# A change to a kernel

A Trainium2 kernel in raw Bass. Each change is traced through the code before it is run; then its result is given, and at the end why.

## The inputs

From the reference program:

~~~python
kernel_name = 'mk_adj_resnorm_d4_adj_r2_2a14a9'
~~~

The reference program's inputs, by name, type and shape:

~~~text
x: float32 [16, 512, 64]
adj: float32 [16, 512, 512]
nodemask: bool [16, 512]
L0_gnn_W1: float32 [64, 128]
L0_gnn_b1: float32 [128]
L0_gnn_W2: float32 [128, 64]
L0_gnn_b2: float32 [64]
L1_gnn_kernel: float32 [64, 64]
L2_gnn_gamma: float32 [64]
L2_gnn_beta: float32 [64]
L2_gnn_W: float32 [64, 64]
L2_gnn_b: float32 [64]
L3_gnn_W1: float32 [64, 64]
L3_gnn_b1: float32 [64]
L3_gnn_W2: float32 [64, 64]
L3_gnn_b2: float32 [64]
L3_gnn_W_ih: float32 [192, 64]
L3_gnn_b_ih: float32 [192]
L3_gnn_W_hh: float32 [192, 64]
L3_gnn_b_hh: float32 [192]
~~~

## The kernel

This version passes the check below. Parts that the changes do not touch are left out, as marked.

~~~python
from contextlib import ExitStack
import concourse.bass as bass
from concourse import mybir
ALU = mybir.AluOpType
ACT = mybir.ActivationFunctionType
DT = mybir.dt
F32, F16, BF16, U16, I16, I32, U8 = DT.float32, DT.float16, DT.bfloat16, DT.uint16, DT.int16, DT.int32, DT.uint8
B, N, C, H = 16, 512, 64, 128
P = 128
NT = N // P
PAIRS = B // 2
G = 16
# ... lines 13 to 18 left out
EPS = 1e-5
SLOTS = 4
# ... lines 21 to 34 left out
ROW_GROUP = (1, 1, 3, 3, 0, 0, 2, 2)
# ... lines 36 to 40 left out
def fields(t):
    at, views = 0, {}
# ... lines 43 to 71 left out
def hold(eng, sem, value, passed):
    eng.wait_ge(sem, value)
    eng.sem_inc(passed, 1)
def half(g, h):
    return [(q, g * SLOTS + q, g) for q in range(h * SLOTS // 2, (h + 1) * SLOTS // 2)]
# ... lines 77 to 89 left out
def build(nc, x_in, adj_in, mask_in, w0a, b0a, w0b, b0b, k1, gamma, beta, w2, b2,
          w3a, b3a, w3b, b3b, w_ih, b_ih, w_hh, b_hh, out):
    ctx = ExitStack()
    with ctx:
        def sb(name, shape, dt):
            return ctx.enter_context(nc.sbuf_tensor(name, shape, dt))
        def sem(name):
            return ctx.enter_context(nc.semaphore(name))
        parts_d = nc.dram_tensor("parts_d", [2, B, C, N], F16, kind="Internal").ap()
        adjt_d = nc.dram_tensor("adjt_d", [B, P, NT, N], BF16, kind="Internal").ap()
        xt_d = nc.dram_tensor("xt_d", [B, C, N], F32, kind="Internal").ap()
        consts_d = nc.dram_tensor("consts_d", [P, CONSTS], F32, kind="Internal").ap()
        x_all = sb("x_all", [P, NT, B, C], F32)
        ident = sb("ident", [P, P], F32)
# ... lines 104 to 108 left out
        stage_w = sb("stage_w", [P, 5, C], F32)
        ones_row = sb("ones_row", [1, P], F32)
# ... lines 111 to 114 left out
        b0b_s = sb("b0b_s", [1, C], F32)
        k1_s = sb("k1_s", [C, C], F32)
# ... lines 117 to 131 stand in the diff
            rows = [bank_ctx.enter_context(nc.psum_tensor(f"rows{i}", [P, 512], F32)) for i in range(2)]
            found_bank = bank_ctx.enter_context(nc.psum_tensor("found_bank", [P, 512], F32))
        ring = [ring_pair[:, i, :] for i in range(2)]
# ... lines 135 to 141 stand in the diff
                return sort_ctx.enter_context(nc.sbuf_tensor(name, shape, dt))
            keys = [ss(f"keys{n}", [P, PAIRS, N], F32) for n in range(2)]
            parts = ss("parts", [P, 3, PAIRS, N], F16)
            steps, size = [], 0
            for p, r, d in comparators(N):
                m = sum(1 for i in range(r, N, 2 * p) if i + p + d <= N)
                steps.append((p, r, d, m, size))
                size += PAIRS * m * p
            swapped = ss("swapped", [P, -(-size // 4) * 4], U8)
            swap = ss("swap", [P, 2, PAIRS * N // 2], F16)
# ... lines 152 to 158 left out
            stage = parts[:, :, :, :].rearrange("p s a n -> p (s a n)").bitcast(F32)
# ... lines 160 to 168 left out
        def sb(name, shape, dt):
            return first_ctx.enter_context(nc.sbuf_tensor(name, shape, dt))
# ... lines 171 to 227 left out
        first_ctx.close()
        sb = outer
# ... lines 230 to 252 stand in the diff
        last_dev = sb("last_dev", [P, B, NT], F32)
        names = """x_loaded w_loaded const cdone xT_ps xT_ev step_done stay_done swap_ready swap_used parts_ready
            parts_out rank_ready rankT_ps rankT_ev mask_ready mT_ps adj_loaded adjb_ready adjT_ps adjT_ev adj_out
            first_picked size_picked sums_ps sums_ev perm_made twos_done stage_ready stage_out consts_in neighT_ready nb_ps middle_ready apart_ready cnt_ps drop_ready rs_ps kept_made kept_ready nv_ps nv_read member_ready cw_ps cw_ev
# ... lines 257 to 263 stand in the diff
        fine_in = [sem(f"fine_in{n}") for n in range(4)]
        adjs_in = [sem(f"adjs_in{q}") for q in range(SLOTS)]
        block = ctx.enter_context(nc.Block())
        flat = "p a b -> p (a b)"
        nb, en, f1, f2, s1, s2 = (small[:, n, :] for n in range(6))
        def xb(b):
            return x_all[:, :, b, :]
# ... lines 271 to 275 left out
        def _(sp):
            for t in range(0, NT, 2):
# ... lines 278 to 292 stand in the diff
                    sp.dma_start(w0a_s[32 * q + 16 * h:32 * q + 16 * h + 16, :], w0a[at:at + 16, :]).then_inc(S["w_loaded"], 16)
            sp.wait_ge(S["stage_ready"], 1)
            sp.dma_start(consts_d, stage[:, 0:CONSTS]).then_inc(S["stage_out"], 16)
            sp.wait_ge(S["xT_ev"], PAIRS)
            for h in range(2):
                sp.dma_start(xt_d.rearrange("(a h) c n -> h c a n", h=2)[h], keys[0][C * h:C * h + C]).then_inc(S["xt_out"], 16)
            sp.wait_ge(S["span_ready"], 1)
            sp.wait_ge(S["unspan_clear"], 1)
            for h in range(2):
                for g8 in range(GROUPS):
                    for i in range(2):
                        to, at = sum_rows(g8) + 16 * i + 4 * (g8 % 4), C * h + 32 * i + 4 * g8
                        sp.dma_start(unspan[to:to + 4, :, h], span_of[at:at + 4, :]).then_inc(S["unspan_in"], 16)
            for s in range(2):
                sp.wait_ge(S["parts_ready"], s + 1)
                for h in range(2):
                    sp.dma_start(parts_d[s].rearrange("(a h) c n -> h c a n", h=2)[h], parts[C * h:C * h + C, s]).then_inc(S["parts_out"], 16)
            def load_adj(b):
                sp.dma_start(adj_f[:, :, :], adj_in[b].rearrange("(t p) n -> p t n", p=P)).then_inc(S["adj_loaded"], 16)
            sp.wait_ge(S["parts_out"], 64)
            load_adj(0)
            sp.dma_start(consts[:, :], consts_d).then_inc(S["consts_in"], 16)
            def fine_part(g8, n, s, lo, hi):
                slots_of = fine_rows[:, :, :].rearrange("p (q s e) n -> p q s e n", s=2, e=2)
                row, to = s * C + 8 * g8, 32 * ROW_GROUP[g8] + 8 * n
                return sp.dma_start(slots_of[to:to + 8, lo:hi, s, ROW_SLOT[g8], :], fine_t[row:row + 8, n, lo:hi, :])
            def place_fine(l):
                hold(sp, S["idxT_ev"], TURNS * l + 1, S["sp_passed"])
                if l == 0:
                    sp.wait_ge(S["cdone"], 4)
# ... lines 323 to 338 left out
            def store_adj(b):
                hold(sp, S["adjT_ev"], NT * b + NT, S["sp_passed"])
                sp.dma_start(adjt_d[b], neigh_t[:, :, :]).then_inc(S["adj_out"], 16)
            def body(b, l, d):
# ... lines 343 to 350 left out
                if d is not None:
# ... lines 352 to 354 left out
                    sp.dma_start(adj_l[:, :, :], adjt_d[d]).then_inc(S["adjl_in"], 16)
                    sp.dma_start(x_t[:, :], xt_d[d]).then_inc(S["x_t_in"], 16)
                if b is not None and b + 1 < B:
                    hold(sp, S["mask_used"], NT * b + NT, S["sp_passed"])
# ... lines 359 to 361 left out
            sp.wait_ge(S["cdone"], 3)
            for b in range(B):
                body(b, b - 1 if b else None, b - 2 if b > 1 else None)
# ... lines 365 to 376 stand in the diff
            sp.wait_ge(S["out_done"], 64)
        @block.gpsimd
        def _(g):
# ... lines 380 to 385 left out
            made(g.memset(ident[:, :], 0.0))
# ... lines 387 to 422 left out
        def _(pe):
            mm, tp = nc.tensor.matmul, nc.tensor.transpose
# ... lines 425 to 509 left out
            def spread(l, u):
                k, g8 = unit(u)
                at = P * (g8 % 4)
                to, behind = spread_bank(l, u)
# ... lines 514 to 519 left out
            def away(l, u):
# ... lines 521 to 532 left out
                mm(rows[u % 2][:, :], sel_f[r:r + 32, :], fine_rows[r:r + 32, 2 * k + ROW_SLOT[g8], :], start=True, stop=False,
                   tile_position=(r, 0), skip_group_check=True)
            def lookup(l, u):
# ... lines 536 to 539 left out
                for h in range(2):
                    for s in range(2):
                        ins = mm(rows[u % 2][C * h:C * h + C, :], table[:, s, GROUPS * h + g8, :], hot[:, u % HOT, h, :], start=False, stop=(s == 1),
                                 skip_group_check=True)
                ins.then_inc(S["row_ps"], 1)
            def total(l, m):
# ... lines 546 to 548 left out
                for u in range(4 * m, 4 * m + 4):
                    g8 = unit(u)[1]
                    to = sum_rows(g8)
                    mm(found_bank[to:to + 32, :], sum_to[:, g8 % 4, :], prod[:, u % DEEP, :], start=(m == 0), stop=(u >= UNITS - 4),
                       skip_group_check=True).then_inc(S["found_ps"], 1)
# ... lines 554 to 603 left out
            def sum_first(b, i):
# ... lines 605 to 607 left out
                for g in range(G - 1):
                    ins = mm(first_sum.rearrange("p (k c) -> p k c", k=TAUS), identb[:, :], plane[:, :, C * g:C * g + C], start=(g == 0), stop=(g == G - 2),
                             skip_group_check=True)
# ... lines 611 to 722 left out
                region(b, b + 1 if b + 1 < B else None, l, d)
            region(None, None, B - 1, B - 2)
# ... lines 725 to 795 stand in the diff
            for t in range(1, NT, 2):
                act.dma_start(x_all[:, t], x_in.rearrange("b (t p) c -> t p b c", p=P)[t]).then_inc(S["x_loaded"], 16)
# ... lines 798 to 804 stand in the diff
            act.wait_ge(S["cdone"], 1)
            for a in range(PAIRS):
                run(perm_2[:, a], place[:, :].rearrange("q (k t) -> q t k", t=2), ACT.Copy).then_inc(S["perm_made"], 1)
            stays = 0
            for n, (p, r, d, m, at) in enumerate(steps):
                if r:
                    act.wait_ge(S["step_done"], n)
                    wait(act, S["stay_done"], stays)
                    for src, dst in zip(staying(keys[n % 2], p, d), staying(keys[1 - n % 2], p, d)):
# ... lines 814 to 816 left out
            def convert_one(b, i):
                run(adj_b[:, i, :], adj_f[:, i, :], ACT.Copy, accum_out=rowsum[:, b, i:i + 1]).then_inc(S["adjb_ready"], 1)
# ... lines 819 to 823 left out
            def keep_one(b, j):
                act.wait_ge(S["adjT_ps"], NT * b + j + 1)
                run(neigh_t[:, j, :], ring[j % 2][:, :].bitcast(BF16)[:, 0:N], ACT.Copy).then_inc(S["adjT_ev"], 1)
# ... lines 827 to 831 left out
            def apart_from(b, i):
# ... lines 833 to 836 left out
                run(apart_of[:, i % 2, :], ring[i % 2][:, :], ACT.Abs, bias=s1[:, i:i + 1]).then_inc(S["apart_ready"], 1)
# ... lines 838 to 866 left out
            def chunk(b, i, n):
# ... lines 868 to 874 left out
                at = slice(512 * (n % 2), 512 * (n % 2) + 512)
                dst = cnt2[:, i % 2, at] if n < 2 else words[:, n // 2, at] if n < 6 else first[:, at]
# ... lines 877 to 944 left out
            def region(t, p, l, d):
# ... lines 946 to 999 left out
                if t is not None:
                    for u, k in enumerate(TURN_ORDER):
                        act.wait_ge(S["idxT_ps"], TURNS * t + u + 1)
                        if k < K:
                            run(idx_t[:, k, :], rows[u % 2][:, :].bitcast(F16)[:, 0:N], ACT.Copy).then_inc(S["idxT_ev"], 1)
                        else:
                            run(fine_t[:, 0, k - K, :], rows[u % 2][:, :].bitcast(BF16)[:, 0:N], ACT.Copy)
                            run(fine_t[:, 1, k - K, :], rows[u % 2][:, :].bitcast(BF16)[:, 0:N], ACT.Square).then_inc(S["idxT_ev"], 1)
# ... lines 1008 to 1019 left out
                region(b, b + 1 if b + 1 < B else None, l, d)
# ... lines 1021 to 1059 stand in the diff
        def _(dve):
            v = nc.vector
            tt, ts, stt = v.tensor_tensor, v.tensor_scalar, v.scalar_tensor_tensor
            count = [0]
            def did(ins):
                ins.then_inc(S["dve_chain"], 1)
                count[0] += 1
                return count[0]
            def need(n):
                if n > 0:
                    dve.wait_ge(S["dve_chain"], n)
            def then(ins):
                need(did(ins))
            def restart():
                need(count[0])
                dve.sem_clear(S["dve_chain"])
                count[0] = 0
            def tell(name):
                need(count[0])
                v.engine_nop().then_inc(S[name], 1)
# ... lines 1080 to 1455 left out
            def region(t_of, p, l, d):
# ... lines 1457 to 1524 left out
                restart()
# ... lines 1526 to 1528 left out
            for b in range(B):
                l, d = b - 1 if b else None, b - 2 if b > 1 else None
                for i in range(NT):
                    select(b, i, l)
# ... lines 1533 to 1633 stand in the diff
            then(v.reciprocal(last_dev[:, :, :], last_dev[:, :, :]))
            for i in range(NT):
                then(tt(x_all[:, i], x_all[:, i], last_mom[:, 0, :, i].unsqueeze(2).to_broadcast([P, B, C]), ALU.subtract))
                then(tt(x_all[:, i], x_all[:, i], last_dev[:, :, i].unsqueeze(2).to_broadcast([P, B, C]), ALU.mult))
                tell("tile_done")
# ... lines 1639 to 1655 left out
    for i, (shape, dtype) in enumerate(_OUTS):
# ... lines 1657 to 1661 left out
~~~

## The check

Each version is built for the chip and then run in the instruction-level simulator with its race detector on. The run must end, and the outputs must be finite and agree with the reference within bounds. A version can fail by a data race, a semaphore race, a deadlock, NaN or inf, wrong values, a read of memory that it has not written, or a refusal by the build. The simulator fills memory that was never written with NaN and refuses most reads of bytes that still belong to an earlier tile.

## Change 1, to the kernel above

~~~diff
--- before.py
+++ after.py
@@ -117,15 +117,16 @@
         rank_t = sb("rank_t", [P, NT, B, C], F16)
         span_of = sb("span_of", [P, 2, PAIRS], F32)
         unspan = sb("unspan", [P, 2, 2, PAIRS], F32)
-        gamma_s = sb("gamma_s", [C, 1], F32)
-        beta_s = sb("beta_s", [C, 1], F32)
-        w2_s = sb("w2_s", [C, C], F32)
-        b2_s = sb("b2_s", [C + 1, C], F32)
-        w3a_s = sb("w3a_s", [C, C], F32)
-        b3a_s = sb("b3a_s", [C, 1], F32)
-        w3b_s = sb("w3b_s", [C + 1, C], F32)
-        wih_s = sb("wih_s", [C + 1, 3 * C], F32)
-        whh_s = sb("whh_s", [C + 1, 3 * C], F32)
+        gamma_s = sb("gamma_s", [P, 1], F32)
+        beta_s = sb("beta_s", [P, 1], F32)
+        w2_s = sb("w2_s", [P, C], F32)
+        b2_s = sb("b2_s", [1, C], F32)
+        w3a_s = sb("w3a_s", [P, C], F32)
+        b3a_s = sb("b3a_s", [P, 1], F32)
+        w3b_s = sb("w3b_s", [P, C], F32)
+        b3b_s = sb("b3b_s", [1, C], F32)
+        bih_s = sb("bih_s", [1, 3 * C], F32)
+        bhh_s = sb("bhh_s", [1, 3 * C], F32)
         with ExitStack() as bank_ctx:
             ring_pair = bank_ctx.enter_context(nc.psum_tensor("ring", [P, 2, 512], F32))
             bcast = bank_ctx.enter_context(nc.psum_tensor("bcast", [P, 3, 512], F32))
@@ -135,7 +136,8 @@
         nb_sum = nv_sum = ring[1][:, 0:NT]
         dense_bank = bcast[:, 2, :]
         size_sum, first_sum = dense_bank[:, 0:TAUS * C], dense_bank[:, TAUS * C:2 * TAUS * C]
-        bank = [ctx.enter_context(nc.psum_tensor(f"bank{i}", [P, 2, 512], F32)) for i in range(SLOTS)]
+        bank = [ctx.enter_context(nc.psum_tensor(f"bank{i}", [P, 2, 512], F32)) for i in range(2)]
+        gates = ctx.enter_context(nc.psum_tensor("gates", [P, 4, 512], F32))
         sort_ctx = ExitStack()
         with sort_ctx:
             def ss(name, shape, dt):
@@ -230,23 +232,38 @@
         def slots(name, shape, dt):
             return [sb(f"{name}{i}", shape, dt) for i in range(SLOTS)]
         adj_s = slots("adj_s", [P, NT, N], BF16)
-        cur = slots("cur", [P, NT, C], F32)
-        cur_t = slots("cur_t", [C + 1, N], F32)
-        mid_t = slots("mid_t", [C + 1, N], F32)
-        msg_t = slots("msg_t", [C + 1, N], F32)
-        lin = slots("lin", [P, NT, C], F32)
-        scl = slots("scl", [P, NT, C], F32)
-        rest = slots("rest", [P, NT, C], F32)
-        cut = slots("cut", [P, 3, NT, C], BF16)
-        gate = slots("gate", [P, NT, 2 * C], F32)
-        cand = slots("cand", [P, NT, C], F32)
-        stat = slots("stat", [P, NT, 6], F32)
-        mom = slots("mom", [P, NT, 2], F32)
-        dev = slots("dev", [P, 2, NT], F32)
-        bn_stat = sb("bn_stat", [C, B, 6], F32)
-        bn_mom = sb("bn_mom", [C, 2], F32)
-        bn_s = sb("bn_s", [C, 4], F32)
-        w2f_s = sb("w2f_s", [C + 1, C], F32)
+        def two(name, shape, dt):
+            return [sb(f"{name}{i}", shape, dt) for i in range(2)]
+        cur = two("cur", [P, NT, 2 * C], F32)
+        cur_t = two("cur_t", [P, N], F32)
+        mid_t = two("mid_t", [P, N], F32)
+        msg_t = two("msg_t", [P, N], F32)
+        lin = two("lin", [P, NT, 2 * C], F32)
+        scl = two("scl", [P, NT, 2 * C], F32)
+        rest = two("rest", [P, NT, 2 * C], F32)
+        cut = two("cut", [P, 3, NT, 2 * C], BF16)
+        gate = two("gate", [P, NT, 2, 2 * C], F32)
+        cand = two("cand", [P, NT, 2 * C], F32)
+        stat = two("stat", [P, NT, 2, 6], F32)
+        mom = two("mom", [P, NT, 2, 2], F32)
+        dev = two("dev", [P, 2, NT, 2], F32)
+        bn_stat = sb("bn_stat", [P, PAIRS, 6], F32)
+        bn_mom = sb("bn_mom", [P, 2], F32)
+        bn_two = sb("bn_two", [P, 2], F32)
+        bn_s = sb("bn_s", [P, 4], F32)
+        stage_two = sb("stage_two", [P, 4, 2, C], F32)
+        mean_of = sb("mean_of", [P, P], F32)
+        shift_of = sb("shift_of", [P, P], F32)
+        w2_two = sb("w2_two", [P, 2 * C], F32)
+        w2f_s = sb("w2f_s", [P, 2 * C], F32)
+        w3a_two = sb("w3a_two", [P, 2 * C], F32)
+        w3b_two = sb("w3b_two", [P, 2 * C], F32)
+        wih_s = sb("wih_s", [P, 3 * C], F32)
+        whh_s = sb("whh_s", [P, 3 * C], F32)
+        b2_two = sb("b2_two", [1, 2 * C], F32)
+        b3b_two = sb("b3b_two", [1, 2 * C], F32)
+        b_gates = sb("b_gates", [1, 4 * C], F32)
+        b2f_s = sb("b2f_s", [P, 2 * C], F32)
         root = sb("root", [P, B, NT], F32)
         inv_root = sb("inv_root", [P, B, NT], F32)
         last_mom = sb("last_mom", [P, 2, B, NT], F32)
@@ -257,7 +274,7 @@
             tile_read cnt_read mask_used idx_ready idxT_ps idxT_ev table_in adjl_in bc_ps place_ps
             odd_in later_in hot_ready row_ps prod_by_act prod_by_dve found_ps nb_read sum_ev xt_out span_ready unspan_clear unspan_in x_t_in x1T_ps x1T_ev gcn_ev h_ps h_ev y_ps z_ready
             sd_ready x1_ready tr_ps split_ready g_ps dve_chain out_done sp_passed pe_passed w23_ready wT_ps
-            l1_done bT_ps bn_read bn_var bn_dev bn_shift b2f_ps w2f_ready roots2 cur_ready xt_ps xt_ev lin_ps
+            l1_done bT_ps bn_read bn_var bn_dev bn_shift b2f_ps w2f_ready bn_half bn_ps m2_ev roots2 cur_ready xt_ps xt_ev lin_ps
             cut_ready agg_ps var_ready dev_ready x3_ready ht_ps ht_ev m1_ps m1_ev m2_ps cut2_ready msg_ps msg_ev
             gate_ps rz_ready cand_ready new_ready graph_done last_var last_dev_ready tile_done""".split()
         S = {n: sem(n) for n in names}
@@ -278,15 +295,17 @@
                 sp.dma_start(x_all[:, t], x_in.rearrange("b (t p) c -> t p b c", p=P)[t]).then_inc(S["x_loaded"], 16)
             for dst, src in ((w0a_x[:, :], w0a), (b0a_s[:, :], b0a.rearrange("(h o) -> h o", o=1)), (w0b_s[:, :], w0b),
                              (b0b_s[:, :], b0b.rearrange("(o c) -> o c", o=1)), (k1_s[:, :], k1), (mask_u[:, :], mask_in),
-                             (gamma_s[:, :], gamma.rearrange("(c o) -> c o", o=1)), (beta_s[:, :], beta.rearrange("(c o) -> c o", o=1)),
-                             (w2_s[:, :], w2), (b2_s[C:C + 1, :], b2.rearrange("(o c) -> o c", o=1)), (w3a_s[:, :], w3a),
-                             (b3a_s[:, :], b3a.rearrange("(c o) -> c o", o=1)), (w3b_s[0:C, :], w3b),
-                             (w3b_s[C:C + 1, :], b3b.rearrange("(o c) -> o c", o=1)),
+                             (b2_s[:, :], b2.rearrange("(o c) -> o c", o=1)), (b3b_s[:, :], b3b.rearrange("(o c) -> o c", o=1)),
                              (stage_w[0:96, 0:2, :], w_ih.rearrange("(s p) c -> p s c", p=96)),
                              (stage_w[0:96, 2:4, :], w_hh.rearrange("(s p) c -> p s c", p=96)),
-                             (wih_s[C:C + 1, :], b_ih.rearrange("(o c) -> o c", o=1)),
-                             (whh_s[C:C + 1, :], b_hh.rearrange("(o c) -> o c", o=1))):
+                             (bih_s[:, :], b_ih.rearrange("(o c) -> o c", o=1)),
+                             (bhh_s[:, :], b_hh.rearrange("(o c) -> o c", o=1))):
                 sp.dma_start(dst, src).then_inc(S["w_loaded"], 16)
+            for g in range(2):
+                at = slice(C * g, C * g + C)
+                for dst, src in ((gamma_s, gamma.rearrange("(c o) -> c o", o=1)), (beta_s, beta.rearrange("(c o) -> c o", o=1)),
+                                 (b3a_s, b3a.rearrange("(c o) -> c o", o=1)), (w2_s, w2), (w3a_s, w3a), (w3b_s, w3b)):
+                    sp.dma_start(dst[at, :], src).then_inc(S["w_loaded"], 16)
             for q in range(4):
                 for h in range(2):
                     at = 32 * h + 16 * (q % 2)
@@ -365,12 +384,12 @@
             body(None, B - 1, B - 2)
             body(None, None, B - 1)
             sp.wait_ge(S["l1_done"], 1)
-            with sp.Fori(0, B // SLOTS) as g0:
-                b0 = g0 * SLOTS
-                for q in range(SLOTS):
-                    b = b0 + q
-                    hold(sp, S["graph_done"], b + 1, S["sp_passed"])
-                    sp.dma_start(adj_s[q][:, :, :], adjt_d[b]).then_inc(adjs_in[q], 16)
+            for a in range(PAIRS):
+                if a >= 2:
+                    sp.wait_ge(S["msg_ps"], a - 1)
+                for g in range(2):
+                    q = 2 * (a % 2) + g
+                    sp.dma_start(adj_s[q][:, :, :], adjt_d[2 * a + g]).then_inc(adjs_in[q], 16)
             for t in range(NT):
                 sp.wait_ge(S["tile_done"], t + 1)
                 sp.dma_start(out.rearrange("b (t p) c -> t p b c", p=P)[t], x_all[:, t]).then_inc(S["out_done"], 16)
@@ -725,71 +744,93 @@
             region(None, None, None, B - 1)
             pe.wait_ge(S["l1_done"], 1)
             for s in range(4):
-                ins = tp(bank[0][0:C, 0, 96 * s:96 * s + 96], stage_w[0:96, s, :], ident[0:96, 0:96])
+                ins = tp(bank[0][:, 0, 96 * s:96 * s + 96], stage_two[0:96, s, :, :].rearrange("p g c -> p (g c)"), ident[0:96, 0:96])
             ins.then_inc(S["wT_ps"], 1)
             pe.wait_ge(S["w23_ready"], 2)
-            for b in range(B):
-                if b >= 2:
-                    pe.wait_ge(S["bn_read"], b - 1)
+            def both(t, a, i):
+                return t[:, i, 2 * a:2 * a + 2, :].rearrange("p g c -> p (g c)")
+            for a in range(PAIRS):
+                if a >= 2:
+                    pe.wait_ge(S["bn_read"], a - 1)
                 for i in range(NT):
-                    ins = tp(bank[b % 2][0:C, 0, P * i:P * i + P], x_all[:, i, b, :], ident[:, :])
+                    ins = tp(bank[a % 2][:, 0, P * i:P * i + P], both(x_all, a, i), ident[:, :])
                 ins.then_inc(S["bT_ps"], 1)
+            pe.wait_ge(S["bn_half"], 1)
+            mm(gates[:, 0, 0:2], mean_of[:, :], bn_two[:, :], start=True, stop=True).then_inc(S["bn_ps"], 1)
             pe.wait_ge(S["bn_shift"], 1)
-            mm(bank[2][C:C + 1, 0, 0:C], bn_s[:, 3:4], w2_s[:, :], start=True, stop=True).then_inc(S["b2f_ps"], 1)
+            mm(gates[:, 1, 0:2 * C], shift_of[:, :], w2_two[:, :], start=True, stop=False)
+            mm(gates[:, 1, 0:2 * C], ones_row[:, :], b2_two[:, :], start=False, stop=True).then_inc(S["b2f_ps"], 1)
             pe.wait_ge(S["w2f_ready"], 1)
-            def turn(q, k, src):
-                for i in range(NT):
-                    ins = tp(bank[q][0:C, k, P * i:P * i + P], src[:, i, :], ident[:, :])
-                return ins
             def stage(new, old):
-                for q, b, g in old:
-                    hold(pe, S["x3_ready"], b + 1, S["pe_passed"])
-                    turn(q, 1, cur[q]).then_inc(S["ht_ps"], 1)
-                for q, b, g in old:
-                    hold(pe, S["ht_ev"], b + 1, S["pe_passed"])
-                    mm(bank[q][0:C, 0, :], w3a_s[:, :], cur_t[q][0:C, :], start=True, stop=True).then_inc(S["m1_ps"], 1)
-                for q, b, g in old:
-                    pe.wait_ge(S["m1_ev"], b + 1)
+                if old is not None:
+                    a, w = old, old % 2
+                    pe.wait_ge(S["x3_ready"], a + 1)
                     for i in range(NT):
-                        ins = mm(bank[q][:, 1, C * i:C * i + C], mid_t[q][:, P * i:P * i + P], w3b_s[:, :], start=True, stop=True)
+                        ins = tp(bank[1][:, 0, P * i:P * i + P], cur[w][:, i, :], ident[:, :])
+                    ins.then_inc(S["ht_ps"], 1)
+                    pe.wait_ge(S["ht_ev"], a + 1)
+                    mm(bank[1][:, 1, :], w3a_two[:, :], cur_t[w][:, :], start=True, stop=True).then_inc(S["m1_ps"], 1)
+                    pe.wait_ge(S["m1_ev"], a + 1)
+                    for i in range(NT):
+                        mm(bank[1][:, 0, P * i:P * i + P], mid_t[w][:, P * i:P * i + P], w3b_two[:, :], start=True, stop=False)
+                        ins = mm(bank[1][:, 0, P * i:P * i + P], ones_row[:, :], b3b_two[:, :], start=False, stop=True)
                     ins.then_inc(S["m2_ps"], 1)
-                for q, b, g in new:
-                    hold(pe, S["cur_ready"], b + 1, S["pe_passed"])
-                    turn(q, 0, cur[q]).then_inc(S["xt_ps"], 1)
-                for q, b, g in new:
-                    pe.wait_ge(S["xt_ev"], b + 1)
+                if new is not None:
+                    a, w = new, new % 2
                     for i in range(NT):
-                        ins = mm(bank[q][:, 1, C * i:C * i + C], cur_t[q][:, P * i:P * i + P], w2f_s[:, :], start=True, stop=True)
+                        ins = tp(bank[0][:, 0, P * i:P * i + P], both(x_all, a, i), ident[:, :])
+                    ins.then_inc(S["xt_ps"], 1)
+                    pe.wait_ge(S["xt_ev"], a + 1)
+                    for i in range(NT):
+                        ins = mm(bank[0][:, 1, P * i:P * i + P], cur_t[w][:, P * i:P * i + P], w2f_s[:, :], start=True, stop=True)
                     ins.then_inc(S["lin_ps"], 1)
-                for q, b, g in old:
-                    pe.wait_ge(S["cut2_ready"], b + 1)
+                if old is not None:
+                    a, w = old, old % 2
+                    pe.wait_ge(S["cut2_ready"], a + 1)
                     for j in range(NT):
                         for s in range(3):
-                            ins = mm(bank[q][0:C, 0, :], cut[q][:, s, j, :], adj_s[q][:, j, :], start=(j == 0 and s == 0), stop=(j == NT - 1 and s == 2))
+                            for g in range(2):
+                                ins = mm(bank[1][C * g:C * g + C, 1, :], cut[w][:, s, j, C * g:C * g + C], adj_s[2 * w + g][:, j, :],
+                                         start=(j == 0 and s == 0), stop=(j == NT - 1 and s == 2), skip_group_check=True)
                     ins.then_inc(S["msg_ps"], 1)
-                for q, b, g in new:
-                    pe.wait_ge(adjs_in[q], 16 * (g + 1))
-                    pe.wait_ge(S["cut_ready"], b + 1)
+                if new is not None:
+                    a, w = new, new % 2
+                    for g in range(2):
+                        pe.wait_ge(adjs_in[2 * w + g], 16 * (a // 2 + 1))
+                    pe.wait_ge(S["cut_ready"], a + 1)
+                    for g in range(2):
+                        for i in range(NT):
+                            to = P * i + C * g
+                            for j in range(NT):
+                                for s in range(3):
+                                    ins = mm(bank[0][:, 0, to:to + C], adj_s[2 * w + g][:, j, P * i:P * i + P], cut[w][:, s, j, C * g:C * g + C],
+                                             start=(j == 0 and s == 0), stop=(j == NT - 1 and s == 2))
+                    ins.then_inc(S["agg_ps"], 1)
+                if old is not None:
+                    a, w = old, old % 2
+                    pe.wait_ge(S["msg_ev"], a + 1)
+                    if a:
+                        pe.wait_ge(S["cand_ready"], a)
                     for i in range(NT):
-                        for j in range(NT):
-                            for s in range(3):
-                                ins = mm(bank[q][:, 0, C * i:C * i + C], adj_s[q][:, j, P * i:P * i + P], cut[q][:, s, j, :],
-                                         start=(j == 0 and s == 0), stop=(j == NT - 1 and s == 2))
-                    ins.then_inc(S["agg_ps"], 1)
-                for q, b, g in old:
-                    pe.wait_ge(S["msg_ev"], b + 1)
-                    for i in range(NT):
-                        dst = bank[q][:, i // 2, 256 * (i % 2):256 * (i % 2) + 256]
-                        mm(dst[:, 0:3 * C], msg_t[q][:, P * i:P * i + P], wih_s[:, :], start=True, stop=False, skip_group_check=True)
-                        mm(dst[:, 0:2 * C], cur_t[q][:, P * i:P * i + P], whh_s[:, 0:2 * C], start=False, stop=True, skip_group_check=True)
-                        ins = mm(dst[:, 3 * C:4 * C], cur_t[q][:, P * i:P * i + P], whh_s[:, 2 * C:3 * C], start=True, stop=True, skip_group_check=True)
+                        of = slice(P * i, P * i + P)
+                        dst = [gates[:, 2 * g + i // 2, 256 * (i % 2):256 * (i % 2) + 256] for g in range(2)]
+                        for g in range(2):
+                            mm(dst[g], ones_row[:, :], b_gates[:, :], start=True, stop=False, skip_group_check=True)
+                        for g in range(2):
+                            r = slice(C * g, C * g + C)
+                            mm(dst[g][:, 0:3 * C], msg_t[w][r, of], wih_s[r, :], start=False, stop=False, skip_group_check=True, tile_position=(C * g, 0))
+                        for g in range(2):
+                            r = slice(C * g, C * g + C)
+                            mm(dst[g][:, 0:2 * C], cur_t[w][r, of], whh_s[r, 0:2 * C], start=False, stop=True, skip_group_check=True, tile_position=(C * g, 0))
+                        for g in range(2):
+                            r = slice(C * g, C * g + C)
+                            ins = mm(dst[g][:, 3 * C:4 * C], cur_t[w][r, of], whh_s[r, 2 * C:3 * C], start=False, stop=True, skip_group_check=True,
+                                     tile_position=(C * g, 0))
                     ins.then_inc(S["gate_ps"], 1)
-            stage(half(0, 0), [])
-            stage(half(0, 1), half(0, 0))
-            with pe.Fori(1, B // SLOTS) as g0:
-                stage(half(g0, 0), half(g0 - 1, 1))
-                stage(half(g0, 1), half(g0, 0))
-            stage([], half(B // SLOTS - 1, 1))
+            stage(0, None)
+            for a in range(1, PAIRS):
+                stage(a, a - 1)
+            stage(None, PAIRS - 1)
         @block.scalar
         def _(act):
             run = nc.scalar.activation
@@ -798,7 +839,7 @@
             for a in range(PAIRS):
                 act.wait_ge(S["xT_ps"], a + 1)
                 run(keys[0][:, a, :], ring[a % 2][:, :], ACT.Copy).then_inc(S["xT_ev"], 1)
-            act.wait_ge(S["w_loaded"], 16 * 26)
+            act.wait_ge(S["w_loaded"], 16 * (12 + 12 + 8))
             run(mask_f[:, :], mask_u[:, :], ACT.Copy).then_inc(S["mask_ready"], 1)
             act.wait_ge(S["mT_ps"], 1)
             run(mask_t[:, :, :].rearrange(flat), bcast[:, 0, 0:NT * B], ACT.Copy).then_inc(S["mask_ready"], 1)
@@ -1021,39 +1062,43 @@
             region(None, None, B - 1, B - 2)
             region(None, None, None, B - 1)
             act.wait_ge(S["wT_ps"], 1)
-            run(wih_s[0:C, :], bank[0][0:C, 0, 0:3 * C], ACT.Copy).then_inc(S["w23_ready"], 1)
-            run(whh_s[0:C, :], bank[0][0:C, 0, 3 * C:6 * C], ACT.Copy).then_inc(S["w23_ready"], 1)
+            run(wih_s[:, :], bank[0][:, 0, 0:3 * C], ACT.Copy).then_inc(S["w23_ready"], 1)
+            run(whh_s[:, :], bank[0][:, 0, 3 * C:6 * C], ACT.Copy).then_inc(S["w23_ready"], 1)
             run(root[:, :, :], rowsum[:, :, :], ACT.Sqrt).then_inc(S["roots2"], 1)
             act.wait_ge(S["bn_var"], 1)
             run(bn_s[:, 1:2], bn_s[:, 0:1], ACT.Sqrt).then_inc(S["bn_dev"], 1)
             def stage(new, old):
-                for q, b, g in old:
-                    act.wait_ge(S["ht_ps"], b + 1)
-                    run(cur_t[q][0:C, :], bank[q][0:C, 1, :], ACT.Copy).then_inc(S["ht_ev"], 1)
-                for q, b, g in old:
-                    act.wait_ge(S["m1_ps"], b + 1)
-                    run(mid_t[q][0:C, :], bank[q][0:C, 0, :], ACT.Relu, bias=b3a_s[:, :]).then_inc(S["m1_ev"], 1)
-                for q, b, g in new:
-                    act.wait_ge(S["xt_ps"], b + 1)
-                    run(cur_t[q][0:C, :], bank[q][0:C, 0, :], ACT.Copy).then_inc(S["xt_ev"], 1)
-                for q, b, g in old:
-                    act.wait_ge(S["msg_ps"], b + 1)
-                    run(msg_t[q][0:C, :], bank[q][0:C, 0, :], ACT.Relu).then_inc(S["msg_ev"], 1)
-                for q, b, g in new:
-                    act.wait_ge(S["var_ready"], b + 1)
-                    run(dev[q][:, 1, :], dev[q][:, 0, :], ACT.Sqrt).then_inc(S["dev_ready"], 1)
-                for q, b, g in old:
-                    act.wait_ge(S["gate_ps"], b + 1)
-                    run(gate[q][:, :, :], bank[q][:, :, :].rearrange("p k (i n) -> p (k i) n", i=2)[:, :, 0:2 * C], ACT.Sigmoid).then_inc(S["rz_ready"], 1)
-                for q, b, g in old:
-                    act.wait_ge(S["cand_ready"], b + 1)
-                    run(cand[q][:, :, :], scl[q][:, :, :], ACT.Tanh).then_inc(S["new_ready"], 1)
-            stage(half(0, 0), [])
-            stage(half(0, 1), half(0, 0))
-            with act.Fori(1, B // SLOTS) as g0:
-                stage(half(g0, 0), half(g0 - 1, 1))
-                stage(half(g0, 1), half(g0, 0))
-            stage([], half(B // SLOTS - 1, 1))
+                if old is not None:
+                    a, w = old, old % 2
+                    act.wait_ge(S["ht_ps"], a + 1)
+                    run(cur_t[w][:, :], bank[1][:, 0, :], ACT.Copy).then_inc(S["ht_ev"], 1)
+                    act.wait_ge(S["m1_ps"], a + 1)
+                    run(mid_t[w][:, :], bank[1][:, 1, :], ACT.Relu, bias=b3a_s[:, :]).then_inc(S["m1_ev"], 1)
+                    act.wait_ge(S["m2_ps"], a + 1)
+                    run(scl[w][:, :, :].rearrange(flat), bank[1][:, 0, :], ACT.Relu).then_inc(S["m2_ev"], 1)
+                if new is not None:
+                    a, w = new, new % 2
+                    act.wait_ge(S["xt_ps"], a + 1)
+                    run(cur_t[w][:, :], bank[0][:, 0, :], ACT.Copy).then_inc(S["xt_ev"], 1)
+                if old is not None:
+                    a, w = old, old % 2
+                    act.wait_ge(S["msg_ps"], a + 1)
+                    run(msg_t[w][:, :], bank[1][:, 1, :], ACT.Relu).then_inc(S["msg_ev"], 1)
+                if new is not None:
+                    a, w = new, new % 2
+                    act.wait_ge(S["var_ready"], a + 1)
+                    run(dev[w][:, 1], dev[w][:, 0], ACT.Sqrt).then_inc(S["dev_ready"], 1)
+                if old is not None:
+                    a, w = old, old % 2
+                    act.wait_ge(S["gate_ps"], a + 1)
+                    for g in range(2):
+                        run(gate[w][:, :, g, :], gates[:, 2 * g:2 * g + 2, :].rearrange("p k (i n) -> p (k i) n", i=2)[:, :, 0:2 * C], ACT.Sigmoid).then_inc(S["rz_ready"], 1)
+                    act.wait_ge(S["cand_ready"], a + 1)
+                    run(cand[w][:, :, :].rearrange(flat), scl[w][:, :, :].rearrange(flat), ACT.Tanh).then_inc(S["new_ready"], 1)
+            stage(0, None)
+            for a in range(1, PAIRS):
+                stage(a, a - 1)
+            stage(None, PAIRS - 1)
             act.wait_ge(S["last_var"], 1)
             run(last_dev[:, :, :], last_mom[:, 1], ACT.Sqrt).then_inc(S["last_dev_ready"], 1)
         @block.vector
@@ -1533,101 +1578,129 @@
                 region(b, b + 1 if b + 1 < B else None, l, d)
             region(None, None, B - 1, B - 2)
             region(None, None, None, B - 1)
-            for q in range(SLOTS):
-                for t in (cur_t, mid_t, msg_t):
-                    did(v.memset(t[q][C:C + 1, :], 1.0))
+            def twice(t):
+                return t.unsqueeze(2).to_broadcast([P, NT, 2, C])
+            did(v.tensor_copy(stage_two[0:96], stage_w[0:96, 0:4, :].unsqueeze(2).to_broadcast([96, 4, 2, C])))
+            for g in range(2):
+                did(tt(mean_of[:, C * g:C * g + C], ident[:, 0:C], ident[:, C:2 * C], ALU.add))
+            then(ts(mean_of[:, :], mean_of[:, :], 0.5, None, ALU.mult))
             tell("l1_done")
-            for b in range(B):
-                dve.wait_ge(S["bT_ps"], b + 1)
-                v.bn_stats(bn_stat[:, b, :], bank[b % 2][0:C, 0, :]).then_inc(S["bn_read"], 1)
-            dve.wait_ge(S["bn_read"], B)
+            for big_w in (w2_two, w3a_two, w3b_two):
+                did(v.memset(big_w[:, :], 0.0))
+            need(count[0])
+            for big_w, one_w in ((w2_two, w2_s), (w3a_two, w3a_s), (w3b_two, w3b_s)):
+                for g in range(2):
+                    did(v.tensor_copy(big_w[C * g:C * g + C, C * g:C * g + C], one_w[C * g:C * g + C, :]))
+            for g in range(2):
+                did(v.tensor_copy(b2_two[:, C * g:C * g + C], b2_s[:, :]))
+                did(v.tensor_copy(b3b_two[:, C * g:C * g + C], b3b_s[:, :]))
+            did(tt(b_gates[:, 0:2 * C], bih_s[:, 0:2 * C], bhh_s[:, 0:2 * C], ALU.add))
+            did(v.tensor_copy(b_gates[:, 2 * C:3 * C], bih_s[:, 2 * C:3 * C]))
+            did(v.tensor_copy(b_gates[:, 3 * C:4 * C], bhh_s[:, 2 * C:3 * C]))
+            for a in range(PAIRS):
+                dve.wait_ge(S["bT_ps"], a + 1)
+                v.bn_stats(bn_stat[:, a, :], bank[a % 2][:, 0, :]).then_inc(S["bn_read"], 1)
+            dve.wait_ge(S["bn_read"], PAIRS)
             then(v.bn_aggr(bn_mom[:, :], bn_stat[:, :, :].rearrange(flat)))
-            then(ts(bn_s[:, 0:1], bn_mom[:, 1:2], EPS, None, ALU.add))
+            did(v.tensor_copy(bn_two[:, 0:1], bn_mom[:, 0:1]))
+            then(tt(bn_two[:, 1:2], bn_mom[:, 0:1], bn_mom[:, 0:1], ALU.mult))
+            then(tt(bn_two[:, 1:2], bn_two[:, 1:2], bn_mom[:, 1:2], ALU.add))
+            tell("bn_half")
+            dve.wait_ge(S["bn_ps"], 1)
+            then(v.tensor_copy(bn_mom[:, :], gates[:, 0, 0:2]))
+            then(tt(bn_s[:, 0:1], bn_mom[:, 0:1], bn_mom[:, 0:1], ALU.mult))
+            then(tt(bn_s[:, 0:1], bn_mom[:, 1:2], bn_s[:, 0:1], ALU.subtract))
+            then(ts(bn_s[:, 0:1], bn_s[:, 0:1], EPS, None, ALU.add))
             tell("bn_var")
             dve.wait_ge(S["bn_dev"], 1)
             then(v.reciprocal(bn_s[:, 1:2], bn_s[:, 1:2]))
             then(tt(bn_s[:, 2:3], bn_s[:, 1:2], gamma_s[:, :], ALU.mult))
             then(tt(bn_s[:, 3:4], bn_s[:, 2:3], bn_mom[:, 0:1], ALU.mult))
             then(tt(bn_s[:, 3:4], beta_s[:, :], bn_s[:, 3:4], ALU.subtract))
+            then(v.tensor_copy(shift_of[:, :], bn_s[:, 3:4].to_broadcast([P, P])))
             tell("bn_shift")
-            did(ts(w2f_s[0:C, :], w2_s[:, :], bn_s[:, 2:3], None, ALU.mult))
-            dve.wait_ge(S["b2f_ps"], 1)
-            did(tt(w2f_s[C:C + 1, :], bank[2][C:C + 1, 0, 0:C], b2_s[C:C + 1, :], ALU.add))
+            did(ts(w2f_s[:, :], w2_two[:, :], bn_s[:, 2:3], None, ALU.mult))
             dve.wait_ge(S["roots2"], 1)
             did(v.reciprocal(inv_root[:, :, :], root[:, :, :]))
+            dve.wait_ge(S["b2f_ps"], 1)
+            did(v.tensor_copy(b2f_s[:, :], gates[:, 1, 0:2 * C]))
             tell("w2f_ready")
-            dve.wait_ge(S["w23_ready"], 2)
-            v.engine_nop().then_inc(S["graph_done"], SLOTS)
             restart()
-            def cut3(q, name):
-                then(v.tensor_copy(cut[q][:, 0], scl[q][:, :, :]))
-                then(tt(rest[q][:, :, :], scl[q][:, :, :], cut[q][:, 0], ALU.subtract))
-                then(v.tensor_copy(cut[q][:, 1], rest[q][:, :, :]))
-                tt(cut[q][:, 2], rest[q][:, :, :], cut[q][:, 1], ALU.subtract).then_inc(S[name], 1)
-            def moments_of(q, src):
+            def cut3(w, name):
+                then(v.tensor_copy(cut[w][:, 0], scl[w][:, :, :]))
+                then(tt(rest[w][:, :, :], scl[w][:, :, :], cut[w][:, 0], ALU.subtract))
+                then(v.tensor_copy(cut[w][:, 1], rest[w][:, :, :]))
+                tt(cut[w][:, 2], rest[w][:, :, :], cut[w][:, 1], ALU.subtract).then_inc(S[name], 1)
+            def moments_of(w, part):
                 for i in range(NT):
-                    did(v.bn_stats(stat[q][:, i, :], src[:, i, :]))
+                    for g in range(2):
+                        did(v.bn_stats(stat[w][:, i, g, :], part(i, g)))
                 need(count[0])
                 for i in range(NT):
-                    did(v.bn_aggr(mom[q][:, i, :], stat[q][:, i, :]))
+                    for g in range(2):
+                        did(v.bn_aggr(mom[w][:, i, g, :], stat[w][:, i, g, :]))
                 need(count[0])
-            def spread_of(t):
-                return t.unsqueeze(2).to_broadcast([P, NT, C])
-            def per_tile(bank_half):
-                return bank_half[:, 0:NT * C].rearrange("p (t c) -> p t c", t=NT)
+            def wide(t):
+                return t.rearrange("p t (g c) -> p t g c", g=2)
+            def per_graph(t, a):
+                return t[:, 2 * a:2 * a + 2, :].rearrange("p g t -> p t g").unsqueeze(3).to_broadcast([P, NT, 2, C])
+            def of_bank(t):
+                return t.rearrange("p (t n) -> p t n", t=NT)
+            def x_of(a):
+                return x_all[:, :, 2 * a:2 * a + 2, :].rearrange("p t g c -> p t (g c)")
             def stage(new, old, done):
-                for q, b, g in new:
-                    v.tensor_copy(cur[q][:, :, :], x_all[:, :, b, :]).then_inc(S["cur_ready"], 1)
-                for q, b, g in old:
-                    dve.wait_ge(S["m2_ps"], b + 1)
-                    then(ts(scl[q][:, :, :], per_tile(bank[q][:, 1]), 0.0, None, ALU.max))
-                    cut3(q, "cut2_ready")
-                for q, b, g in new:
-                    dve.wait_ge(S["lin_ps"], b + 1)
-                    did(v.tensor_copy(lin[q][:, :, :], per_tile(bank[q][:, 1])))
-                    then(tt(scl[q][:, :, :], per_tile(bank[q][:, 1]), spread_of(inv_root[:, b, :]), ALU.mult))
-                    cut3(q, "cut_ready")
-                for q, b, g in done:
-                    moments_of(q, x_all[:, :, b, :])
-                    did(v.tensor_copy(last_mom[:, 0, b, :], mom[q][:, :, 0]))
-                    did(ts(last_mom[:, 1, b, :], mom[q][:, :, 1], EPS, None, ALU.add))
-                for q, b, g in new:
-                    dve.wait_ge(S["agg_ps"], b + 1)
-                    dve.wait_ge(S["cut_ready"], b + 1)
-                    then(tt(rest[q][:, :, :], per_tile(bank[q][:, 0]), spread_of(root[:, b, :]), ALU.mult))
-                    then(tt(lin[q][:, :, :], lin[q][:, :, :], rest[q][:, :, :], ALU.subtract))
-                    then(stt(out=lin[q][:, :, :], in0=lin[q][:, :, :], scalar=0.01, in1=lin[q][:, :, :], op0=ALU.mult, op1=ALU.max))
-                    then(tt(cur[q][:, :, :], cur[q][:, :, :], lin[q][:, :, :], ALU.add))
-                    moments_of(q, cur[q])
-                    ts(dev[q][:, 0, :], mom[q][:, :, 1], EPS, None, ALU.add).then_inc(S["var_ready"], 1)
-                for q, b, g in new:
-                    then(tt(cur[q][:, :, :], cur[q][:, :, :], spread_of(mom[q][:, :, 0]), ALU.subtract))
-                for q, b, g in new:
-                    dve.wait_ge(S["dev_ready"], b + 1)
-                    then(v.reciprocal(dev[q][:, 1, :], dev[q][:, 1, :]))
-                    tt(cur[q][:, :, :], cur[q][:, :, :], spread_of(dev[q][:, 1, :]), ALU.mult).then_inc(S["x3_ready"], 1)
-                for q, b, g in old:
-                    dve.wait_ge(S["rz_ready"], b + 1)
-                    dve.wait_ge(S["cut2_ready"], b + 1)
-                    pieces = bank[q][:, :, :].rearrange("p k (i n) -> p (k i) n", i=2)
-                    then(tt(scl[q][:, :, :], pieces[:, :, 3 * C:4 * C], gate[q][:, :, 0:C], ALU.mult))
-                    tt(scl[q][:, :, :], pieces[:, :, 2 * C:3 * C], scl[q][:, :, :], ALU.add).then_inc(S["cand_ready"], 1)
-                for q, b, g in old:
-                    dve.wait_ge(S["new_ready"], b + 1)
-                    then(tt(rest[q][:, :, :], cur[q][:, :, :], cand[q][:, :, :], ALU.subtract))
-                    then(tt(rest[q][:, :, :], rest[q][:, :, :], gate[q][:, :, C:2 * C], ALU.mult))
-                    then(tt(cand[q][:, :, :], cand[q][:, :, :], rest[q][:, :, :], ALU.add))
-                    did(tt(x_all[:, :, b, :], cur[q][:, :, :], cand[q][:, :, :], ALU.add))
-                    tell("graph_done")
-            stage(half(0, 0), [], [])
-            stage(half(0, 1), half(0, 0), [])
-            restart()
-            with dve.Fori(1, B // SLOTS) as g0:
-                stage(half(g0, 0), half(g0 - 1, 1), half(g0 - 1, 0))
-                stage(half(g0, 1), half(g0, 0), half(g0 - 1, 1))
-                restart()
-            stage([], half(B // SLOTS - 1, 1), half(B // SLOTS - 1, 0))
-            stage([], [], half(B // SLOTS - 1, 1))
+                if old is not None:
+                    a, w = old, old % 2
+                    dve.wait_ge(S["m2_ev"], a + 1)
+                    cut3(w, "cut2_ready")
+                if new is not None:
+                    a, w = new, new % 2
+                    dve.wait_ge(S["lin_ps"], a + 1)
+                    then(tt(lin[w][:, :, :], of_bank(bank[0][:, 1, :]), b2f_s[:, :].unsqueeze(1).to_broadcast([P, NT, 2 * C]), ALU.add))
+                    then(tt(wide(scl[w][:, :, :]), wide(lin[w][:, :, :]), per_graph(inv_root, a), ALU.mult))
+                    cut3(w, "cut_ready")
+                if done is not None:
+                    a, w = done, done % 2
+                    moments_of(w, lambda i, g: x_all[:, i, 2 * a + g, :])
+                    did(v.tensor_copy(last_mom[:, 0, 2 * a:2 * a + 2, :].rearrange("p g t -> p t g"), mom[w][:, :, :, 0]))
+                    then(ts(last_mom[:, 1, 2 * a:2 * a + 2, :].rearrange("p g t -> p t g"), mom[w][:, :, :, 1], EPS, None, ALU.add))
+                if new is not None:
+                    a, w = new, new % 2
+                    dve.wait_ge(S["agg_ps"], a + 1)
+                    dve.wait_ge(S["cut_ready"], a + 1)
+                    then(tt(wide(rest[w][:, :, :]), wide(of_bank(bank[0][:, 0, :])), per_graph(root, a), ALU.mult))
+                    then(tt(lin[w][:, :, :], lin[w][:, :, :], rest[w][:, :, :], ALU.subtract))
+                    then(stt(out=lin[w][:, :, :], in0=lin[w][:, :, :], scalar=0.01, in1=lin[w][:, :, :], op0=ALU.mult, op1=ALU.max))
+                    then(tt(cur[w][:, :, :], x_of(a), lin[w][:, :, :], ALU.add))
+                    moments_of(w, lambda i, g: cur[w][:, i, C * g:C * g + C])
+                    ts(dev[w][:, 0], mom[w][:, :, :, 1], EPS, None, ALU.add).then_inc(S["var_ready"], 1)
+                    then(tt(wide(cur[w][:, :, :]), wide(cur[w][:, :, :]), mom[w][:, :, :, 0].unsqueeze(3).to_broadcast([P, NT, 2, C]), ALU.subtract))
+                    dve.wait_ge(S["dev_ready"], a + 1)
+                    then(v.reciprocal(dev[w][:, 1], dev[w][:, 1]))
+                    tt(wide(cur[w][:, :, :]), wide(cur[w][:, :, :]), dev[w][:, 1].unsqueeze(3).to_broadcast([P, NT, 2, C]), ALU.mult).then_inc(S["x3_ready"], 1)
+                if old is not None:
+                    a, w = old, old % 2
+                    dve.wait_ge(S["rz_ready"], 2 * a + 2)
+                    dve.wait_ge(S["cut2_ready"], a + 1)
+                    pieces = gates[:, :, :].rearrange("p (g k) (i n) -> p g (k i) n", g=2, i=2)
+                    for g in range(2):
+                        did(tt(scl[w][:, :, C * g:C * g + C], pieces[:, g, :, 3 * C:4 * C], gate[w][:, :, g, 0:C], ALU.mult))
+                    need(count[0])
+                    for g in range(2):
+                        did(tt(scl[w][:, :, C * g:C * g + C], pieces[:, g, :, 2 * C:3 * C], scl[w][:, :, C * g:C * g + C], ALU.add))
+                    tell("cand_ready")
+                    dve.wait_ge(S["new_ready"], a + 1)
+                    dve.wait_ge(S["x3_ready"], a + 1)
+                    then(tt(rest[w][:, :, :], cur[w][:, :, :], cand[w][:, :, :], ALU.subtract))
+                    then(tt(wide(rest[w][:, :, :]), wide(rest[w][:, :, :]), gate[w][:, :, :, C:2 * C], ALU.mult))
+                    then(tt(cand[w][:, :, :], cand[w][:, :, :], rest[w][:, :, :], ALU.add))
+                    then(tt(x_of(a), cur[w][:, :, :], cand[w][:, :, :], ALU.add))
+            stage(0, None, None)
+            stage(1, 0, None)
+            for a in range(2, PAIRS):
+                stage(a, a - 1, a - 2)
+            stage(None, PAIRS - 1, PAIRS - 2)
+            stage(None, None, PAIRS - 1)
             restart()
             v.engine_nop().then_inc(S["last_var"], 1)
             dve.wait_ge(S["last_dev_ready"], 1)
~~~

### Trace

1. Hunks in order.
- Layer-2 constants change shape. `gamma_s`, `beta_s`, `w2_s`, `w3a_s`, `b3a_s` and `w3b_s` go to 128 partitions, the biases become one-row tiles, and `wih_s`/`whh_s` move further down.
- PSUM: `bank` drops from four to two tensors of two banks, and `gates` of four banks is added.
- Layer-2 buffers become two sets holding a pair of graphs each. New are `stage_two`, `mean_of`, `shift_of`, `bn_two`, the `*_two` weights, `b_gates` and `b2f_s`.
- Semaphores `bn_half`, `bn_ps` and `m2_ev` are added.
- The SP queue has a new weight load list and an unrolled `adj_s` load gated on `msg_ps`.
- PE: pairwise transposes, a batch-norm combine matmul, and row-tiled gate matmuls.
- ACT: `w_loaded` target `16 * (12 + 12 + 8)`, a new stage order, and Relu of m2 into `scl`.
- DVE: builds the new constants, has new batch-norm steps, and its stages are unrolled.

2. PSUM space. `bank` takes 2 x 2 banks and `gates` 4, so 8 in all. The earlier tensors ring 2, bcast 3, rows 2 and found 1 also made 8 and sit in `bank_ctx`. It fits.

3. Load count. The first list has w0a_x, b0a, w0b, b0b, k1, mask, b2, b3b, two stage_w, bih and bhh: 12. The `g` loop gives 2 x 6 = 12, and `w0a_s` gives 8. 32 increments of 16 match the ACT wait. Any other wait on `w_loaded` is in lines left out.

4. Weight transposes. `stage_two[0:96, s]` is 96 x 128, so its transpose is 128 x 96, and four of them fill columns 0 to 383 of one bank. Columns 0:192 go to `wih_s` and 192:384 to `whh_s`. DVE writes `stage_two` before `tell("l1_done")`, and PE waits on `l1_done`. Shape and order hold.

5. How DVE orders itself. `did(ins)` adds an increment of `dve_chain` and returns. `then(ins)` is `need(did(ins))`, so it issues the instruction first and waits only afterwards. A `then` thus protects what follows it, not its own inputs. Any input written by a plain `did` needs a wait that covers it, such as a later `then` or a `need(count[0])`, or an explicit drain, before its reader.

6. The constants before `l1_done`, under that rule:
`did(v.tensor_copy(stage_two[0:96], ...))` is increment n+1.
`did(tt(mean_of[:, C * g:C * g + C], ident[:, 0:C], ident[:, C:2 * C], ALU.add))` for g = 0 and 1 gives n+2 and n+3. They write columns 0:64 and 64:128 of `mean_of`.
`then(ts(mean_of[:, :], mean_of[:, :], 0.5, None, ALU.mult))` is n+4. It reads all 128 columns and writes them back.
Does any wait stand between n+3 and n+4? None is printed: the wait for n+4 comes after the `ts`, and the one in `tell("l1_done")` later still. So the `ts` has an unordered read-after-write and write-after-write on both halves. The Trainium skill's Vector engine page says the drain between DVE operations does not make a same-engine read-after-write safe, and a tail of the previous output was measured stale. Nothing but a wait or an explicit drain orders these, and none is used here. This is a data race on `mean_of`, on every schedule.

7. Is the same pattern harmless elsewhere? The three `big_w` memsets are followed by `need(count[0])` before the block copies. In `bn_two`, a `did` copy to column 0 precedes a `then` on column 1, whose input `bn_mom` was already waited for, so bytes are disjoint. `moments_of` has a `need` between `bn_stats` and `bn_aggr`. The two candidate loops also have one between them. `mean_of` is the exception.

8. Batch-norm maths. `mean_of[k, m]` is 0.5 where k and m agree modulo 64, so the matmul averages both halves of mean and E[x²]. `bn_s[:,0]` becomes E[x²] - mean² + EPS. `shift_of` broadcasts the shift over columns, and with the block-diagonal `w2_two` every output row is shift·w2, to which b2 is added. The values are right if `mean_of` is read intact.

9. Bank reuse on PE. In stage(1, 0), PE waits `x3_ready` >= 1 before writing `bank[0][:, 0]`; DVE's reads of lin and agg for pair 0 come earlier and were waited for. For a middle trip a = 4, old = 3, `x3_ready` >= 4 covers pair 3 alike. In the last one, stage(None, 7), only `bank[1]` and `gates` are written. `bank[1][:, 0]` takes m2 of pair a, read by ACT with `m2_ev`, and DVE waits `m2_ev` before the next pair's `x3_ready`. `bank[1][:, 1]` is free once `msg_ev` is met.

10. `gates` reuse. For pair a, PE waits `cand_ready` >= a, which `tell` gives after both readings of pair a-1, and DVE had waited `rz_ready` for 2(a-1)+2. ACT's sigmoid is covered too.

11. Row tiles. For g = 0 the output lies in gates banks 0 and 1, for g = 1 in banks 2 and 3, so the two main row tiles never share a bank. However, the `ones_row` matmul runs from row 0 into `dst[1]`, and the (64, 0) matmul writes the same bank soon afterwards. The Trainium skill warns that different row tiles must not write one bank at once, and issue order need not keep them apart. One other matmul lies between, so this is a possible second fault, less certain than step 6.

12. `adj_s`. For a = 2, SP waits `msg_ps` >= 1, the last use of pair 0; for a = 7 it waits for 6, the end of pair 5. PE's thresholds 16 * (a // 2 + 1) run 16, 16, 32, 32 up to 64. They match one load per slot each two pairs.

13. `scl[w]`: ACT writes it for old a after `m2_ps`, which follows `x3_ready` of a, when DVE's `cut_ready` split was complete. Tanh reads it after `cand_ready`, and DVE rewrites it two pairs later, after `new_ready`. Ordered.

14. Weighing. Counts, banks and stage handshakes hold. The certain fault is the unwaited `ts` on `mean_of`, met before any layer-2 matmul; the row-tile sharing in the gates is only a possible one, less certain. The forecast is that the race detector reports the `mean_of` write and read as a data race.

Verdict before the run: it fails with a data race (chance of passing: 9 in 100).

### Result

The version failed with a data race.

~~~text
RaceCondition: Single-core race (core 0)
READ(mean_of) without proper synchronization with prior op WRITE(mean_of) which is DVE instruction #4880, but this READ is only synchronized with DVE instructions through #4878.
Prior Instruction I-36559 : DVE TensorTensor out=[dt.float32@mean_of_set:[[128, 128], [1, 64]]] in=[dt.float32@ident_set:[[128, 128], [1, 64]], dt.float32@ident_set+64:[[128, 128], [1, 64]]] op=AluOpType.add  update:S[dve_chain]++1
Current Instruction I-36561 : DVE TensorScalarPtr out=[dt.float32@mean_of_set:[[128, 128], [1, 128]]] in=[dt.float32@mean_of_set:[[128, 128], [1, 128]], 0.5] op0=AluOpType.mult reverse0=False op1=AluOpType.bypass reverse1=False apply_transpose=False is_tensor_scalar_addr=False is_scalar_tensor_tensor=False is_tensor_tensor_scan=False negate_second_output=False  update:S[dve_chain]++1
~~~

## Trying a fix

Step 6 found it. The message's WRITE, I-36559, DVE instruction #4880, is the add at g = 0, that step's n+2; the READ, I-36561, is the `ts` scaling by 0.5. Synchronization through #4878 fits a last wait at n, before the `stage_two` copy.

~~~diff
--- before.py
+++ after.py
@@ -1584,4 +1584,5 @@
             for g in range(2):
                 did(tt(mean_of[:, C * g:C * g + C], ident[:, 0:C], ident[:, C:2 * C], ALU.add))
+            need(count[0])
             then(ts(mean_of[:, :], mean_of[:, :], 0.5, None, ALU.mult))
             tell("l1_done")
~~~

`need(count[0])` waits for both adds before the `ts` reads or overwrites either half of `mean_of`. It adds no increment and no storage, so counts and space stay as they were. The other printed `did` writes have a wait before their readers. The remaining risk is a fault that the early stop hid, chiefly the gates' bias matmuls sharing banks with the (64, 0) row tile, or aliasing with left-out buffers. The handshakes recount correctly, so a pass is likely. Chance of passing: 77 in 100.

The patched version passed the check.

The patched version passed, which confirms the missing wait as the fault. The patch cures it: both adds are complete before the scale, and only the overlap of the scale with these adds and with the `stage_two` copy is given up, since all three share `dve_chain`. No part of the change is undone. It was not run on a chip, and the pass does not settle the forecast's doubt about the (64, 0) row tile.

## Why change 1 failed

The deciding rule comes from the Trainium skill's Vector engine page: the DRAIN does not make a same-engine read-after-write safe without a semaphore. Before the change there was no `mean_of`, and the memsets in this place had no reader ahead of `tell("l1_done")`, which waits.

The page also reports that one intervening DVE operation removed the staleness it measured. The g = 0 half has one in between; the g = 1 half has none. The ordering is missing on a chip too, but whether this scale would read stale values was not run.

The trace in hindsight. The forecast was right. Steps 5 and 6 decided it, and both hold; the message names the g = 0 half, and the g = 1 half was equally unguarded.

Step 11's doubt stays open. The patched version still has the `ones_row` matmul into `dst[1]`, then one other matmul, then the `tile_position=(C * g, 0)` matmul at g = 1, row 64, into the same bank. The simulator's pass does not settle that on a chip.

The pass does show that the handshakes of steps 9, 10, 12 and 13 satisfy the checker. Step 3 left other `w_loaded` waits to omitted lines.

To carry over. When DVE code mixes an unwaited helper such as `did` with one that waits only after issuing, such as `then`, check that a wait stands between each write and the first instruction that reads or rewrites those bytes.
